# A change to a kernel

A Trainium2 kernel in raw Bass. Each change is traced through the code before it is run; then its result is given, and at the end why.

## The inputs

From the reference program:

~~~python
kernel_name = 'mk_decoder_preln_d1_seqx_r8_c8e0a4'
~~~

The reference program's inputs, by name, type and shape:

~~~text
x: float32 [32, 128, 128]
ctx_768: float32 [32, 128, 96]
L0_attn_Wh: float32 [128, 128]
L0_attn_bh: float32 [128]
L0_attn_Wq: float32 [128, 128]
L0_attn_bq: float32 [128]
L0_attn_Wk: float32 [128, 128]
L0_attn_bk: float32 [128]
L0_attn_Wv: float32 [128, 128]
L0_attn_bv: float32 [128]
L0_attn_beta: float32 [128]
L0_attn_ln_w: float32 [128]
L0_attn_ln_b: float32 [128]
L0_attn_Wo: float32 [128, 128]
L0_attn_bo: float32 [128]
L0_xattn_Wq: float32 [128, 1024]
L0_xattn_Wk: float32 [96, 1024]
L0_xattn_Wv: float32 [96, 1024]
L0_xattn_Wo: float32 [1024, 128]
L0_xattn_bo: float32 [128]
L0_ffn_gate_w: float32 [128, 8]
L0_ffn_sh_gate: float32 [128, 256]
L0_ffn_sh_up: float32 [128, 256]
L0_ffn_sh_down: float32 [256, 128]
L0_ffn_rt_gate: float32 [8, 128, 256]
L0_ffn_rt_up: float32 [8, 128, 256]
L0_ffn_rt_down: float32 [8, 256, 128]
~~~

## The kernel

This version passes the check below. Parts that the changes do not touch are left out, as marked.

~~~python
from contextlib import ExitStack
import concourse.bass as bass
from concourse import mybir
F32 = mybir.dt.float32
F32R = mybir.dt.float32r
BF16 = mybir.dt.bfloat16
I32 = mybir.dt.int32
ALU = mybir.AluOpType
ACT = mybir.ActivationFunctionType
AX = mybir.AxisListType
P = 128
class Ring:
# ... lines 13 to 16 left out
    def add(self, name, engine):
        self.index[name] = len(self.order)
        self.nth.append(self.engine.count(engine) + 1)
        self.order.append(name)
        self.engine.append(engine)
# ... lines 22 to 25 left out
    def freed(self, name):
        k = self.index[name]
        return self.emptied[self.engine[k]], self.nth[k]
# ... lines 29 to 36 left out
def decoder_layer(nc, x, ctx_in, Wh, bh, Wq, bq, Wk, bk, Wv, bv, beta, ln_w, ln_b, Wo, bo,
                  XWq, XWk, XWv, XWo, Xbo, gate_w, sh_gate, sh_up, sh_down, rt_gate, rt_up, rt_down,
                  r_scratch, routed, out):
    B, S, D = x.shape
    DE = ctx_in.shape[2]
    INNER = XWq.shape[1]
    DH = 64
    XH = INNER // DH
    AH = 16
    E, _, I = rt_gate.shape
    GB = 4
    NG = B // GB
    NC = 4
    NK = INNER // P
    EPS = 1e-5
# ... lines 52 to 59 left out
    with ctx:
        def sb(name, shape, dt=F32):
            return ctx.enter_context(nc.sbuf_tensor(name, shape, dt))
        def sem(name):
            return ctx.enter_context(nc.semaphore(name))
# ... lines 65 to 69 left out
        wo = sb("wo", [P, D])
        bq_col = sb("bq_col", [P, 1])
        b_hkv = sb("b_hkv", [P, 3 * D])
        beta_bc = sb("beta_bc", [P, D])
        lnw_bc = sb("lnw_bc", [P, D])
        lnb_bc = sb("lnb_bc", [P, D])
        bo_bc = sb("bo_bc", [P, D])
        xbo_bc = sb("xbo_bc", [P, D])
        xwq_hi = sb("xwq_hi", [P, INNER], F32R)
        xwq_lo = sb("xwq_lo", [P, INNER], F32R)
        xwk_hi = sb("xwk_hi", [DE, INNER], F32R)
        xwk_lo = sb("xwk_lo", [DE, INNER], F32R)
        xwv_hi = sb("xwv_hi", [DE, INNER], F32R)
        xwv_lo = sb("xwv_lo", [DE, INNER], F32R)
        xwo = sb("xwo", [P, NK, D])
        xin = sb("xin", [P, 2, GB, D])
# ... lines 86 to 91 left out
        xn = sb("xn", [P, GB, D])
        xnT = sb("xnT", [P, GB * S])
        qsT = sb("qsT", [P, GB * S])
        hkv = sb("hkv", [P, GB, 3 * D + AH])
        kvm = sb("kvm", [P, GB, KVW])
        rden1 = sb("rden1", [P, GB, AH])
        attn = sb("attn", [P, GB, D])
        hw = sb("hw", [P, GB, D])
# ... lines 100 to 105 stand in the diff
        rstd = sb("rstd", [P, 3, GB])
        qT = sb("qT", [P, 2, NK, 2 * S])
        kT = sb("kT", [P, 2, NK, 2 * S])
# ... lines 109 to 115 left out
        gate = sb("gate", [P, E])
        sh_gu = sb("sh_gu", [P, 2 * I])
        sh_dn = sb("sh_dn", [P, I // P, D])
        before = sb("before", [P, P], BF16)
# ... lines 120 to 123 left out
        st3 = sb("st3", [P, GB, 6])
        mv3 = sb("mv3", [P, 2, GB, 2])
        var3 = sb("var3", [P, GB])
# ... lines 127 to 149 left out
        part = sb("part", [1, E, E])
# ... lines 151 to 159 left out
        rawq = prob[:, 0, 0:INNER]
        rawk = prob[0:DE, 0, INNER:2 * INNER]
        rawv = prob[0:DE, 1, 0:INNER]
# ... lines 163 to 174 left out
        act4T = carve(2, I)
        yo = probT[:, 0, 0:RING * D].rearrange("p (a b) -> p a b", a=RING)
        bank = [ctx.enter_context(nc.psum_tensor(f"bank{i}", [P, 512], F32)) for i in range(8)]
# ... lines 178 to 183 stand in the diff
        wr_in = sem("routed_weights_landed")
        x_in = [sem("x_landed_even"), sem("x_landed_odd")]
        c_in = [sem("ctx_landed_even"), sem("ctx_landed_odd")]
        consts = sem("constants_ready")
# ... lines 188 to 194 stand in the diff
        k_sig = sem("k_sigmoid")
        hi_in = [sem("ctxT_high_part"), sem("x1T_high_part")]
        gate_in = sem("gate_terms")
        x1_in = sem("x1_ready")
        x1b_in = sem("x1_and_bias_ready")
        chain = sem("dve_chain")
        s_ready = sem("scores_ready")
        max_done = sem("row_max_done")
        exp_done = sem("exp_done")
# ... lines 204 to 210 stand in the diff
        oh_in = sem("onehot_ready")
        tanh_in = sem("gate_tanh")
        act_in = sem("ffn_activation")
# ... lines 214 to 231 left out
        at_copied = sem("activation_turned_copied")
        dn_ready = sem("down_ready")
        y_done = sem("y_done")
# ... lines 235 to 261 stand in the diff
                    "turn gated": [(10, "act")], "output": [(11, "dve")], "turn context": [(13, "dve")],
                    "turn x1": [(12, "dve")]}
        F_BANKS = {"turn h": [("h", "act")], "logits": [("l", "dve")],
# ... lines 265 to 273 stand in the diff
            for b in range(NC):
                if live(n):
                    r1.add(("T", n, b), "act")
# ... lines 277 to 283 stand in the diff
                    r1.add(("out", n - 1), "dve")
                if b == 2 and live(n):
                    r1.add(("PV", n, 0), "act")
                for g, step in steps_at(PE_S1, S1_AT, n, b):
                    for u, engine in S1_BANKS[step]:
                        r2.add((g, u), engine)
                for g, step in steps_at(PE_F, F_AT, n, b):
# ... lines 291 to 297 stand in the diff
        @block.sync
        def _(sp):
            def load_x(g):
                sp.dma_start(xin[:, g % 2], x[GB * g:GB * g + GB].rearrange("b s d -> s b d"))\
                    .then_inc(x_in[g % 2], 16)
# ... lines 303 to 322 stand in the diff
            sp.dma_start(sh_dn[:], sh_down.rearrange("(k p) n -> p k n", p=P)).then_inc(wm_in, 16)
            sp.wait_ge(consts, CONSTS)
            sp.dma_start(routed[E * REGION:E * REGION + P, :], blank[:]).then_inc(blank_in, 16)
            for g in range(2, NG):
                sp.wait_ge(x1_in, g - 1)
                load_x(g)
                sp.wait_ge(*r2.made((g - 2, 13)))
                load_ctx(g)
            sp.wait_ge(s_ready, 4 * B)
            gu_v = rt_gu.rearrange("p (e c) -> p e c", e=E)
            sp.dma_start(gu_v[:, :, 0:I], rt_gate.rearrange("e h i -> h e i")).then_inc(wr_in, 16)
            sp.dma_start(gu_v[:, :, I:], rt_up.rearrange("e h i -> h e i")).then_inc(wr_in, 16)
            sp.dma_start(rt_dn.rearrange("p (k n) -> p k n", n=D),
                         rt_down.rearrange("e (k p) n -> p (e k) n", p=P)).then_inc(wr_in, 16)
            sp.wait_ge(table, 1)
            for e in range(E):
                tail = sp.value_load(tail_i[0:1, e:e + 1], min_val=e * REGION, max_val=e * REGION + TOKENS)
                sp.dma_start(routed[bass.ds(tail, P), :], blank[:]).then_inc(blank_in, 16)
            sp.wait_ge(blank_in, 16 * (E + 1))
            sp.wait_ge(routed_in[0], 16 * B // 2)
            sp.wait_ge(routed_in[1], 16 * B // 2)
            sp.wait_ge(table, TABLE_CHAIN)
            for j in range(TILES):
                if j >= RING:
                    sp.wait_ge(out_in[j % RING], 16 * (j // RING))
                first_row = sp.value_load(row_tab[0:1, j:j + 1], min_val=0, max_val=E * REGION)
                sp.dma_start(rec[:, j % RING, :], routed[bass.ds(first_row, P), :]).then_inc(rec_in[j % RING], 16)
        @block.gpsimd
# ... lines 351 to 369 stand in the diff
                    nc.gpsimd.tensor_tensor(hb[:], hkv[:, :, 0:D], spread(lnb_bc[:], 1, GB), ALU.mult)\
                        .then_inc(gate_in, 1)
                if step == "rstd of attention":
                    rstd_of(1, g)
                if step == "rstd of x1":
                    rstd_of(2, g)
                if step == "residual":
# ... lines 377 to 390 stand in the diff
                        pool.wait_ge(routed_in[g % 2], 16 * GB * (g // 2))
                    pool.wait_ge(score_in, g + 1)
                    nc.gpsimd.tensor_tensor(record[:, g % 2, :, 0:D], h3[:], spread(score[:, 1], 2, D), ALU.mult)\
# ... lines 394 to 405 left out
            def norm_probs(m, c):
# ... lines 407 to 409 left out
                nc.gpsimd.tensor_tensor(view, view, spread(rden[:, m % 2, c * NC:(c + 1) * NC], 2, S), ALU.mult)\
                    .then_inc(norm_done, 1)
            nc.gpsimd.memset(neg_half[:], -0.5).then_inc(consts, 1)
            nc.gpsimd.memset(ident[:], 0.0).then_inc(consts, 1)
            pool.wait_ge(consts, 2)
# ... lines 415 to 431 stand in the diff
            pool.wait_ge(consts, CONSTS_S1 + 1)
            nc.gpsimd.affine_select(out=before[:], in_=before[:], compare_op=ALU.is_gt, fill=0.0, base=0,
                                    pattern=[[1, P]], channel_multiplier=-1).then_inc(consts, 1)
            nc.gpsimd.memset(ones16[:], 1.0).then_inc(consts, 1)
            ramp = dict(channel_multiplier=0, allow_small_or_imprecise_dtypes=True)
            nc.gpsimd.iota(expert_m[:], [[0, GB], [1, E]], base=-E, **ramp).then_inc(consts, 1)
            nc.gpsimd.iota(next_row[:], [[REGION, E]], base=0, **ramp).then_inc(consts, 1)
            nc.gpsimd.memset(blank[:, 0:2 * D], 0.0).then_inc(consts, 1)
            nc.gpsimd.iota(blank[:, 2 * D:].bitcast(I32), [[0, 1]], base=TOKENS, channel_multiplier=1)\
                .then_inc(consts, 1)
            s1(0, "rstd of attention")
            nc.gpsimd.iota(region[:], [[REGION, E]], base=0, **ramp).then_inc(consts, 1)
            nc.gpsimd.iota(steps[:], [[0, E], [P, TOKENS // P]], base=0, **ramp).then_inc(consts, 1)
            nc.gpsimd.iota(tile_no[:], [[1, TILES], [0, E]], base=0, **ramp).then_inc(consts, 1)
            nc.gpsimd.iota(tile_off[:], [[P, TILES]], base=0, **ramp).then_inc(consts, 1)
            nc.gpsimd.memset(upto[:], 1.0).then_inc(consts, 1)
# ... lines 448 to 454 stand in the diff
                        norm_probs(n, 2)
                        norm_probs(n, 3)
                    if b == 2 and live(n + 1):
                        norm_probs(n + 1, 0)
                        norm_probs(n + 1, 1)
                    for g, step in steps_at(POOL_S1, S1_AT, n, b):
                        if g > 0 or step not in EARLY:
                            s1(g, step)
                    for g, step in steps_at(POOL_F, F_AT, n, b):
# ... lines 464 to 474 left out
        def _(dve):
            linked = [0]
            def link(ins):
                ins.then_inc(chain, 1)
                linked[0] += 1
                dve.wait_ge(chain, linked[0])
            def stats_of(k, src):
                for b in range(GB):
                    last = nc.vector.bn_stats(stats[:, k, b, :], src[:, b, :])
# ... lines 484 to 490 stand in the diff
            def s1(g, step):
# ... lines 492 to 497 stand in the diff
                        if u == 1 and g > 0:
                            dve.wait_ge(gate_in, g)
                        nc.vector.tensor_tensor(hkv[:, u - 1, 0:3 * D], ps[:, 0:3 * D], b_hkv[:], ALU.add)\
                            .then_inc(r2.emptied["dve"], 1)
                if step == "mask":
                    for u in (6, 7):
                        ps = made(r2, (g, u))
                        for j in range(2):
                            last = nc.vector.tensor_tensor(kvm[:, 2 * (u - 6) + j, :],
                                                           ps[:, j * KVW:(j + 1) * KVW], head_mask[:], ALU.mult)
                        last.then_inc(r2.emptied["dve"], 1)
                if step == "attention":
                    for u in (8, 9):
# ... lines 511 to 513 left out
                        link(nc.vector.reciprocal(rden1[:, b0:b0 + 2, :], v[:, :, D:KVW]))
                        for j in range(2):
                            last = nc.vector.tensor_tensor(
                                attn[:, b0 + j, :].rearrange("p (m h) -> p m h", h=AH),
                                v[:, j, 0:D].rearrange("p (m h) -> p m h", h=AH),
                                spread(rden1[:, b0 + j, :], 1, D // AH), ALU.mult)
                        last.then_inc(r2.emptied["dve"], 1)
                    dve.wait_ge(*r2.freed((g, 9)))
                    stats_of(1, attn)
                if step == "gating, first half":
                    dve.wait_ge(stat_in[1], g + 1)
                    dve.wait_ge(gate_in, g + 1)
                    for b in range(GB):
                        last = nc.vector.scalar_tensor_tensor(out=attn[:, b, :], in0=attn[:, b, :],
                                                              scalar=mv[:, 1, b, 0:1], in1=hw[:, b, :],
                                                              op0=ALU.subtract, op1=ALU.mult)
                    link(last)
                if step == "gating, second half":
                    dve.wait_ge(rstd_in[1], g + 1)
                    for b in range(GB):
                        last = nc.vector.scalar_tensor_tensor(out=attn[:, b, :], in0=attn[:, b, :],
                                                              scalar=rstd[:, 1, b:b + 1], in1=hb[:, b, :],
                                                              op0=ALU.mult, op1=ALU.add)
                    last.then_inc(normed[1], 1)
                if step == "x1":
# ... lines 539 to 544 stand in the diff
                    dve.wait_ge(*r2.freed((g, 11)))
                    nc.vector.scalar_tensor_tensor(out=x1[:], in0=x1[:], scalar=0.0, in1=xin[:, g % 2],
# ... lines 547 to 552 stand in the diff
                    nc.vector.tensor_tensor(ctxT_lo[:, g % 2], ps[0:DE, :], ctxT_hi[:, g % 2].bitcast(F32),
                                            ALU.subtract).then_inc(r2.emptied["dve"], 1)
                if step == "x1^T low":
                    ps = made(r2, (g, 12))
                    dve.wait_ge(hi_in[1], g + 1)
                    nc.vector.tensor_tensor(xn2T_lo[:, g % 2], ps[:], xn2T_hi[:, g % 2].bitcast(F32),
                                            ALU.subtract).then_inc(r2.emptied["dve"], 1)
            def ffn(g, step):
                if step == "normalise":
                    dve.wait_ge(rstd3_in, g + 1)
                    for b in range(GB):
                        last = nc.vector.tensor_scalar(h3[:, b, :], x2[:, g % 2, b, :], mv3[:, g % 2, b, 0:1],
                                                       rstd3[:, b:b + 1], ALU.subtract, ALU.mult)
                    last.then_inc(h3_in, 1)
                if step == "route":
# ... lines 568 to 573 left out
                    dve.wait_ge(*r2.freed((g, "l")))
                    link(nc.vector.tensor_tensor(found[:], found[:], expert_m[:], ALU.mult))
                    link(nc.vector.tensor_reduce(pick[:], found[:], AX.X, ALU.min))
                    nc.vector.tensor_tensor(onehot[:], expert_m[:], spread(pick[:], 2, E), ALU.is_equal)\
                        .then_inc(oh_in, 1)
                if step in ("activate 0", "activate 1"):
# ... lines 580 to 582 left out
                    nc.vector.scalar_tensor_tensor(out=act3[:, k, :], in0=tanh3[:], scalar=1.0, in1=gps[:],
                                                   op0=ALU.add, op1=ALU.mult).then_inc(r2.emptied["dve"], 1)
                    ups = made(r2, (g, f"u{k}"))
                    dve.wait_ge(*r2.freed((g, f"g{k}")))
                    nc.vector.scalar_tensor_tensor(out=act3[:, k, :], in0=act3[:, k, :], scalar=0.5, in1=ups[:],
                                                   op0=ALU.mult, op1=ALU.mult).then_inc(r2.emptied["dve"], 1)
                if step == "rows":
# ... lines 590 to 597 left out
                    link(nc.vector.tensor_tensor(rank[:], rank[:], onehot[:], ALU.mult))
                    link(nc.vector.tensor_reduce(row_f[:], rank[:], AX.X, ALU.add))
# ... lines 600 to 602 left out
                if step == "shared":
# ... lines 604 to 606 left out
                    nc.vector.tensor_tensor(record[:, g % 2, :, D:2 * D], ps[:].rearrange("p (b n) -> p b n", n=D),
                                            x2[:, g % 2], ALU.add).then_inc(r2.emptied["dve"], 1)
                    dve.wait_ge(*r2.freed((g, "d")))
# ... lines 610 to 619 left out
            def empty_qk(part, pair, i):
                ps = made(r1, (part, pair, i))
                dst = qT if part == "q" else kT
                nc.vector.tensor_copy(dst[:, pair % 2, 2 * i:2 * i + 2, :],
                                      ps[:].rearrange("p (k n) -> p k n", k=2)).then_inc(r1.emptied["dve"], 1)
            def empty_v(m, half):
                ps = made(r1, ("v", m, half))
                nc.vector.tensor_copy(V[:, m % 2, half * 512:(half + 1) * 512], ps[:])\
                    .then_inc(r1.emptied["dve"], 1)
            def residual(m):
                g, b = m // GB, m % GB
                ps = made(r1, ("out", m))
                dve.wait_ge(x1b_in, g + 1)
                nc.vector.tensor_tensor(x2[:, g % 2, b, :], ps[:, 0:D], x1b[:, g % 3, b, :], ALU.add)\
# ... lines 634 to 640 stand in the diff
                    ins.then_inc(table, 1)
                    count[0] += 1
                    dve.wait_ge(table, count[0])
                next_link(nc.vector.tensor_tensor(cnt[:], next_row[0:1, :], region[:], ALU.subtract))
                next_link(nc.vector.tensor_tensor(over[:], spread(cnt[:], 2, TOKENS // P), steps[:], ALU.is_gt))
                next_link(nc.vector.tensor_reduce(ntiles[:], over[:], AX.X, ALU.add))
                next_link(nc.vector.tensor_tensor(part[:], spread(ntiles[:], 1, E), upto[:], ALU.mult))
                next_link(nc.vector.tensor_reduce(tiles_to[:], part[:], AX.X, ALU.add))
                next_link(nc.vector.tensor_tensor(passed[:], spread(tiles_to[:], 1, TILES), tile_no[:], ALU.is_le))
                next_link(nc.vector.tensor_reduce(t_expert[:], passed[:], AX.X, ALU.add))
                next_link(nc.vector.tensor_tensor(before_t[:], passed[:], spread(ntiles[:], 1, TILES), ALU.mult))
                next_link(nc.vector.tensor_reduce(t_first[:], before_t[:], AX.X, ALU.add))
                next_link(nc.vector.scalar_tensor_tensor(out=t_row[:], in0=t_first[:], scalar=-float(P),
                                                         in1=tile_off[:], op0=ALU.mult, op1=ALU.add))
                next_link(nc.vector.scalar_tensor_tensor(out=t_row[:], in0=t_expert[:], scalar=float(REGION),
                                                         in1=t_row[:], op0=ALU.mult, op1=ALU.add))
# ... lines 657 to 659 left out
            for n in range(FIRST, LAST + 1):
                for b in range(NC):
# ... lines 662 to 664 left out
                        reciprocal(n + 1, 0)
                    if b % 2 == 0 and live(n + 1):
                        row_max(n + 1, b)
# ... lines 668 to 692 stand in the diff
                        if g == 0 and step == "route":
                            dve.wait_ge(consts, CONSTS)
                        ffn(g, step)
                        if g == NG - 1 and step == "rows":
                            dve.wait_ge(*r2.freed((g, "k")))
                            nc.vector.tensor_copy(tail_i[:], next_row[0:1, :]).then_inc(table, 1)
                            tile_table()
            def activate(j):
# ... lines 701 to 704 left out
                nc.vector.scalar_tensor_tensor(out=act4[:, j % 2], in0=tanh4[:, j % 2], scalar=1.0, in1=ps[:, 0:I],
                                               op0=ALU.add, op1=ALU.mult).then_inc(act_half, 1)
                dve.wait_ge(act_half, j + 1)
                nc.vector.scalar_tensor_tensor(out=act4[:, j % 2], in0=act4[:, j % 2], scalar=0.5,
                                               in1=ps[:, I:2 * I], op0=ALU.mult, op1=ALU.mult)\
                    .then_inc(act_done, 1)
            def finish(j):
# ... lines 712 to 714 left out
                nc.vector.tensor_tensor(yo[:, j % RING, :], bank[6 + j % 2][:, 0:D], rec[:, j % RING, D:2 * D],
                                        ALU.add).then_inc(y_done, 1)
# ... lines 717 to 722 left out
        def _(act):
# ... lines 724 to 726 left out
            def s1(g, step):
                if step == "copy x^T":
                    nc.scalar.copy(xnT[:], made(r2, (g, 0))[:]).then_inc(r2.emptied["act"], 1)
                if step == "sigmoids":
                    ps = made(r2, (g, 5))
                    if g == 0:
                        act.wait_ge(w_in, 16 * 5)
                    nc.scalar.activation(qsT[:], ps[:], ACT.Sigmoid, bias=bq_col[:]).then_inc(r2.emptied["act"], 1)
                    act.wait_ge(*r2.freed((g, 4)))
                    nc.scalar.activation(hkv[:, :, D:2 * D], hkv[:, :, D:2 * D], ACT.Sigmoid).then_inc(k_sig, 1)
                if step == "copy gated^T":
                    nc.scalar.copy(gT[:], made(r2, (g, 10))[:]).then_inc(r2.emptied["act"], 1)
                if step == "context high":
                    nc.scalar.copy(ctxT_hi[:, g % 2], made(r2, (g, 13))[0:DE, :]).then_inc(hi_in[0], 1)
                if step == "x1^T high":
                    nc.scalar.copy(xn2T_hi[:, g % 2], made(r2, (g, 12))[:]).then_inc(hi_in[1], 1)
            def ffn(g, step):
                if step == "copy h^T":
                    nc.scalar.copy(h3T[:], made(r2, (g, "h"))[:]).then_inc(r2.emptied["act"], 1)
# ... lines 746 to 760 left out
            def empty_T(m, c):
                nc.scalar.copy(probT[:, m % 2, c * 512:(c + 1) * 512], made(r1, ("T", m, c))[:])\
                    .then_inc(r1.emptied["act"], 1)
            def empty_PV(m, j):
                nc.scalar.copy(oT[:, m % 2, j * 512:(j + 1) * 512], made(r1, ("PV", m, j))[:])\
                    .then_inc(r1.emptied["act"], 1)
            def empty_qk(part, pair, i):
                ps = made(r1, (part, pair, i))
                dst = qT if part == "q" else kT
                nc.scalar.copy(dst[:, pair % 2, 2 * i:2 * i + 2, :],
                               ps[:].rearrange("p (k n) -> p k n", k=2)).then_inc(r1.emptied["act"], 1)
            bc = lambda v: v.partition_broadcast(P)
            act.dma_start(b_hkv[:, 0:D], bc(bh)).then_inc(wb_in, 16)
# ... lines 774 to 806 stand in the diff
                if j < TILES:
                    act.wait_ge(ft_ready, j + 1)
                    nc.scalar.copy(recT[:, j % 2], bank[j % 2][:, 0:P]).then_inc(ft_copied, 1)
# ... lines 810 to 815 left out
                if 0 <= j - 2 < TILES:
# ... lines 817 to 819 left out
                    nc.scalar.copy(act4T[:, j % 2], bank[4 + j % 2][:, 0:I]).then_inc(at_copied, 1)
        @block.tensor
        def _(pe):
            def claim(ring, name):
                tenant = ring.tenant(name)
                if tenant is not None:
                    pe.wait_ge(*ring.freed(tenant))
                return ring.bank(name)
            def turned(g, u, src, wide=D):
                ps = claim(r2, (g, u))
                for b in range(GB):
                    last = pe.transpose(ps[0:wide, b * S:(b + 1) * S], src[:, b, 0:wide], ident[:])
                last.then_inc(r2.ready, 1)
            def s1(g, step):
                if step == "turn x":
                    pe.wait_ge(normed[0], g + 1)
                    turned(g, 0, xn)
                if step in ("project first pair", "project second pair"):
                    pe.wait_ge(*r2.freed((g, 0)))
                    for u in ((1, 2) if step == "project first pair" else (3, 4)):
# ... lines 840 to 844 left out
                if step == "k^T v":
# ... lines 846 to 853 left out
                if step == "q k^T v":
                    for u in (8, 9):
                        ps = claim(r2, (g, u))
                        pe.wait_ge(*r2.freed((g, u - 2)))
# ... lines 858 to 862 left out
                if step == "turn gated":
                    pe.wait_ge(normed[1], g + 1)
                    turned(g, 10, attn)
                if step == "output":
# ... lines 867 to 873 stand in the diff
                    last.then_inc(r2.ready, 1)
                if step == "turn context":
                    pe.wait_ge(c_in[g % 2], 16 * (g // 2 + 1))
# ... lines 877 to 883 stand in the diff
                    turned(g, "h", h3)
                if step == "logits":
                    ps = claim(r2, (g, "l"))
                    pe.wait_ge(*r2.freed((g, "h")))
                    if g == 0:
                        pe.wait_ge(wm_in, 16 * 4)
                    for b in range(GB):
                        last = pe.matmul(ps[:, b * E:(b + 1) * E], h3T[:, b * S:(b + 1) * S], gate[:],
                                         start=True, stop=True)
                    last.then_inc(r2.ready, 1)
                if step in ("gate and up 0", "gate and up 1"):
# ... lines 895 to 911 left out
                if step == "down":
                    ps = claim(r2, (g, "d"))
                    pe.wait_ge(*r2.freed((g, "u1")))
                    for b in range(GB):
                        for k in range(I // P):
                            last = pe.matmul(ps[:, b * D:(b + 1) * D], act3[:, k, b * S:(b + 1) * S], sh_dn[:, k, :],
                                             start=(k == 0), stop=(k == I // P - 1))
                    last.then_inc(r2.ready, 1)
# ... lines 920 to 927 stand in the diff
                    for half in range(2):
                        rows = slice(DH * half, DH * half + DH)
                        last = pe.matmul(bank[half][:, i * S:(i + 1) * S], qT[rows, pair % 2, 4 * j + i, cols],
                                         kT[rows, pair % 2, 4 * j + i, cols], start=True, stop=True)
                        if i == 3:
                            last.then_inc(s_ready, 1)
            def turn_probs(m, c):
                ps = claim(r1, ("T", m, c))
# ... lines 936 to 939 left out
                last.then_inc(r1.ready, 1)
            def prob_v(m, j):
                ps = claim(r1, ("PV", m, j))
                pe.wait_ge(*r1.freed(("v", m, j)))
                pe.wait_ge(*r1.freed(("T", m, 2 * j + 1)))
# ... lines 945 to 948 left out
                                         V[:, m % 2, h * DH:(h + 1) * DH], probT[:, m % 2, p * S:(p + 1) * S],
                                         start=True, stop=True)
                last.then_inc(r1.ready, 1)
# ... lines 952 to 957 stand in the diff
                last.then_inc(r1.ready, 1)
            def product3(ps, w_hi_, w_lo_, t_hi, t_lo):
# ... lines 960 to 962 left out
            def make_qk(part, pair, i):
                ps = claim(r1, (part, pair, i))
                g = pair // 2
                cols = slice((pair % 2) * 2 * S, (pair % 2) * 2 * S + 2 * S)
# ... lines 967 to 973 stand in the diff
                    if part == "q":
                        last = product3(dst, xwq_hi[:, w], xwq_lo[:, w], xn2T_hi[:, g % 2, cols],
                                        xn2T_lo[:, g % 2, cols])
                    else:
                        last = product3(dst, xwk_hi[:, w], xwk_lo[:, w], ctxT_hi[:, g % 2, cols],
                                        ctxT_lo[:, g % 2, cols])
                last.then_inc(r1.ready, 1)
            def make_v(m, half):
                ps = claim(r1, ("v", m, half))
                g, b = m // GB, m % GB
                keys, cols = slice(b * S, (b + 1) * S), slice(half * 512, (half + 1) * 512)
                if m == 0:
                    pe.wait_ge(w_lo, 3)
                product3(ps[:], ctxT_hi[:, g % 2, keys], ctxT_lo[:, g % 2, keys], xwv_hi[:, cols], xwv_lo[:, cols])\
                    .then_inc(r1.ready, 1)
            pe.wait_ge(consts, CONSTS_FIRST)
            for n in range(FIRST, LAST + 1):
                for b in range(NC):
# ... lines 992 to 997 left out
                    if qk_of(n, b):
                        make_qk(*qk_of(n, b))
# ... lines 1000 to 1005 left out
                    for g, step in steps_at(PE_S1, S1_AT, n, b):
                        if g == 0 and step == "project first pair":
# ... lines 1008 to 1013 left out
            pe.wait_ge(*r2.freed((NG - 1, "d")))
# ... lines 1015 to 1069 left out
~~~

## The check

Each version is built for the chip and then run in the instruction-level simulator with its race detector on. The run must end, and the outputs must be finite and agree with the reference within bounds. A version can fail by a data race, a semaphore race, a deadlock, NaN or inf, wrong values, a read of memory that it has not written, or a refusal by the build. The simulator fills memory that was never written with NaN and refuses most reads of bytes that still belong to an earlier tile.

## Change 1, to the kernel above

~~~diff
--- before.py
+++ after.py
@@ -100,6 +100,7 @@
         hb = sb("hb", [P, GB, D])
         gT = sb("gT", [P, GB * S])
         x1 = sb("x1", [P, GB, D])
+        x1n = sb("x1n", [P, GB, D])
         stats = sb("stats", [P, 3, GB, 6])
         mv = sb("mv", [P, 3, GB, 2])
         var_eps = sb("var_eps", [P, 3, GB])
@@ -178,6 +179,7 @@
         w_in = sem("s1_weights_landed")
         wx_in = [sem("cross_q_weights_landed"), sem("cross_k_weights_landed"), sem("cross_v_weights_landed")]
         wo_in = sem("output_weights_landed")
+        xwo_in = sem("cross_output_weights_landed")
         wb_in = sem("bias_rows_landed")
         wl_in = sem("norm_and_output_rows_landed")
         wm_in = sem("ffn_weights_landed")
@@ -188,7 +190,6 @@
         w_hi = sem("cross_weights_high_part")
         w_lo = sem("cross_weights_low_part")
         stat_in = [sem("stats_of_x"), sem("stats_of_attention"), sem("stats_of_x1")]
-        eps_in = [sem("var_of_x"), sem("var_of_attention"), sem("var_of_x1")]
         rstd_in = [sem("rstd_of_x"), sem("rstd_of_attention"), sem("rstd_of_x1")]
         centred = [sem("x_centred"), sem("x1_centred")]
         normed = [sem("x_normalised"), sem("attention_gated"), sem("x1_normalised")]
@@ -204,7 +205,6 @@
         rec_done = sem("reciprocal_done")
         norm_done = sem("probabilities_normalised")
         x2_in = sem("x2_statistics")
-        eps3 = sem("ffn_var")
         rstd3_in = sem("ffn_rstd")
         h3_in = sem("ffn_normalised")
         top_in = sem("top_logit")
@@ -235,27 +235,29 @@
         r1 = Ring(bank[2:6], sem("r1_made"), {"act": sem("r1_emptied_act"), "dve": sem("r1_emptied_dve")})
         r2 = Ring(bank[6:8], sem("r2_made"), {"act": sem("r2_emptied_act"), "dve": sem("r2_emptied_dve")})
         FIRST, LAST = -7, B + GB
-        S1_AT = [-7, -5] + [GB * g - 7 for g in range(2, NG)]
+        S1_AT = [FIRST] + [GB * g - 6 for g in range(1, NG)]
         F_AT = [GB * g + GB for g in range(NG)]
         PE_S1 = {(0, 2): "turn x", (0, 3): "project first pair", (1, 0): "project second pair",
                  (1, 1): "project q", (1, 2): "k^T v", (1, 3): "q k^T v", (2, 2): "turn gated",
-                 (2, 3): "output", (3, 0): "turn context", (3, 2): "turn x1"}
+                 (2, 0): "turn context", (2, 3): "output", (3, 2): "turn x1"}
         ACT_S1 = {(0, 2): "copy x^T", (1, 1): "sigmoids", (2, 2): "copy gated^T",
-                  (3, 0): "context high", (3, 2): "x1^T high"}
+                  (2, 0): "context high", (3, 2): "x1^T high"}
         DVE_S1 = {(0, 0): "stats of x", (0, 3): "first pair", (1, 0): "second pair", (1, 2): "mask",
                   (1, 3): "attention", (2, 0): "gating, first half", (2, 1): "gating, second half",
-                  (2, 3): "x1", (3, 0): "context low", (3, 2): "x1^T low"}
+                  (2, 1.5): "context low", (2, 3): "x1", (3, 2): "x1^T low"}
         POOL_S1 = {(0, 0): "rstd of x", (0, 1): "normalise x", (1, 1): "gate terms",
-                   (1, 3): "rstd of attention", (2, 3): "rstd of x1", (3, 0): "residual",
-                   (3, 1): "normalise x1"}
+                   (1, 3): "rstd of attention", (2, 3): "rstd of x1", (3, 0): "normalise x1",
+                   (3, 1): "residual"}
         PE_F = {(1, 0): "turn h", (1, 1): "logits", (1, 2): "gate and up 0", (1, 3): "rank",
                 (3, 0): "gate and up 1", (4, 1): "down"}
         ACT_F = {(1, 0): "copy h^T", (1, 1): "score", (1, 2): "tanh 0", (3, 0): "tanh 1"}
         DVE_F = {(0, 3): "normalise", (1, 1): "route", (1, 2): "activate 0", (1, 3): "rows",
                  (3, 0): "activate 1", (4, 1): "shared"}
         POOL_F = {(0, 2): "rstd", (2, 0): "record", (4, 2): "scatter"}
+        MOVED = {(1, "stats of x"): (-4, 3), (1, "rstd of x"): (-4, 2), (1, "normalise x"): (-4, 3)}
         def steps_at(table_, starts, n, b):
-            return [(g, table_[n - a, b]) for g, a in enumerate(starts) if (n - a, b) in table_]
+            return [(g, step) for g, a in enumerate(starts) for (slot, beat), step in table_.items()
+                    if MOVED.get((g, step), (a + slot, int(beat))) == (n, b)]
         S1_BANKS = {"turn x": [(0, "act")], "project first pair": [(1, "dve"), (2, "dve")],
                     "project second pair": [(3, "dve"), (4, "dve")], "project q": [(5, "act")],
                     "k^T v": [(6, "dve"), (7, "dve")], "q k^T v": [(8, "dve"), (9, "dve")],
@@ -265,9 +267,13 @@
                    "gate and up 0": [("g0", "dve"), ("u0", "dve")], "rank": [("k", "dve")],
                    "gate and up 1": [("g1", "dve"), ("u1", "dve")], "down": [("d", "dve")]}
         def qk_of(n, i):
-            part = "q" if n % 2 else "k"
+            if n == -4:
+                return "k", 0, i
+            part = "k" if n % 2 else "q"
             pair = (n + 3) // 2 if n % 2 else (n + 2) // 2
-            return (part, pair, i) if 0 <= pair < B // 2 else None
+            return (part, pair, i) if (part == "k") <= pair < B // 2 else None
+        def qk_engine(n, i):
+            return "act" if i % 2 or n == -4 else "dve"
         def live(m):
             return 0 <= m < B
         for n in range(FIRST, LAST + 1):
@@ -277,7 +283,7 @@
                 if b % 2 and live(n + 1):
                     r1.add(("v", n + 1, b // 2), "dve")
                 if qk_of(n, b):
-                    r1.add(qk_of(n, b), "act" if b % 2 else "dve")
+                    r1.add(qk_of(n, b), qk_engine(n, b))
                 if b == 0 and live(n - 1):
                     r1.add(("PV", n - 1, 1), "act")
                 if b == 1 and live(n - 1):
@@ -291,7 +297,8 @@
                     for u, engine in F_BANKS[step]:
                         r2.add((g, u), engine)
         CONSTS_FIRST = 3
-        CONSTS_S1 = CONSTS_FIRST + 2 + D // AH + 1
+        CONSTS_BIAS = CONSTS_FIRST + 3
+        CONSTS_S1 = CONSTS_BIAS + D // AH
         CONSTS = CONSTS_S1 + 13
         TABLE_CHAIN = 14
         block = ctx.enter_context(nc.Block())
@@ -303,20 +310,25 @@
             def load_ctx(g):
                 sp.dma_start(ctx_nat[:, g % 2], ctx_in[GB * g:GB * g + GB].rearrange("b s d -> s b d"))\
                     .then_inc(c_in[g % 2], 16)
+            bc = lambda v: v.partition_broadcast(P)
             load_x(0)
             sp.dma_start(wkvh[:, 0:D], Wh).then_inc(w_in, 16)
             sp.dma_start(wkvh[:, D:2 * D], Wk).then_inc(w_in, 16)
             sp.dma_start(wkvh[:, 2 * D:], Wv).then_inc(w_in, 16)
             sp.dma_start(wq[:], Wq).then_inc(w_in, 16)
             sp.dma_start(bq_col[:], bq.rearrange("(p o) -> p o", o=1)).then_inc(w_in, 16)
+            sp.dma_start(rawk, XWk).then_inc(wx_in[0], 16)
+            sp.dma_start(lnw_bc[:], bc(ln_w)).then_inc(wl_in, 16)
+            sp.dma_start(lnb_bc[:], bc(ln_b)).then_inc(wl_in, 16)
+            sp.dma_start(wo[:], Wo).then_inc(wo_in, 16)
+            sp.dma_start(rawq, XWq).then_inc(wx_in[1], 16)
+            load_ctx(0)
+            sp.dma_start(bo_bc[:], bc(bo)).then_inc(wl_in, 16)
+            sp.dma_start(xbo_bc[:], bc(Xbo)).then_inc(wl_in, 16)
+            sp.dma_start(rawv, XWv).then_inc(wx_in[2], 16)
             load_x(1)
-            sp.dma_start(wo[:], Wo).then_inc(wo_in, 16)
-            load_ctx(0)
-            sp.dma_start(rawq, XWq).then_inc(wx_in[0], 16)
-            sp.dma_start(rawk, XWk).then_inc(wx_in[1], 16)
-            sp.dma_start(rawv, XWv).then_inc(wx_in[2], 16)
             load_ctx(1)
-            sp.dma_start(xwo[:], XWo.rearrange("(j p) n -> p j n", p=P)).then_inc(wo_in, 16)
+            sp.dma_start(xwo[:], XWo.rearrange("(j p) n -> p j n", p=P)).then_inc(xwo_in, 16)
             sp.dma_start(gate[:], gate_w).then_inc(wm_in, 16)
             sp.dma_start(sh_gu[:, 0:I], sh_gate).then_inc(wm_in, 16)
             sp.dma_start(sh_gu[:, I:], sh_up).then_inc(wm_in, 16)
@@ -351,19 +363,19 @@
         def _(pool):
             def rstd_of(k, g):
                 pool.wait_ge(stat_in[k], g + 1)
-                nc.gpsimd.tensor_scalar(var_eps[:, k], mv[:, k, :, 1], EPS, None, ALU.add).then_inc(eps_in[k], 1)
-                pool.wait_ge(eps_in[k], g + 1)
                 nc.gpsimd.tensor_tensor(rstd[:, k], var_eps[:, k], neg_half[:], ALU.pow).then_inc(rstd_in[k], 1)
             def normalise(dst, src, k, c, g):
                 pool.wait_ge(rstd_in[k], g + 1)
                 nc.gpsimd.tensor_tensor(dst, src, spread(mv[:, k, :, 0], 2, D), ALU.subtract).then_inc(centred[c], 1)
-                pool.wait_ge(centred[c], g + 1)
+                pool.wait_ge(centred[c], g)
                 nc.gpsimd.tensor_tensor(dst, dst, spread(rstd[:, k], 2, D), ALU.mult).then_inc(normed[k], 1)
             def s1(g, step):
                 if step == "rstd of x":
                     rstd_of(0, g)
-                if step == "normalise x":
+                if step == "normalise x" and g > 0:
                     normalise(xn[:], xin[:, g % 2], 0, 0, g)
+                if step == "normalise x1" and g > 0:
+                    normalise(x1n[:], x1[:], 2, 1, g)
                 if step == "gate terms":
                     pool.wait_ge(*r2.freed((g, 4)))
                     nc.gpsimd.tensor_tensor(hw[:], hkv[:, :, 0:D], spread(lnw_bc[:], 1, GB), ALU.mult)
@@ -377,14 +389,9 @@
                     pool.wait_ge(x1_in, g + 1)
                     nc.gpsimd.tensor_tensor(x1b[:, g % 3], x1[:], spread(xbo_bc[:], 1, GB), ALU.add)\
                         .then_inc(x1b_in, 1)
-                if step == "normalise x1":
-                    pool.wait_ge(x1b_in, g + 1)
-                    normalise(x1[:], x1[:], 2, 1, g)
             def ffn(g, step):
                 if step == "rstd":
-                    pool.wait_ge(x2_in, GB * (g + 1))
-                    nc.gpsimd.tensor_scalar(var3[:], mv3[:, g % 2, :, 1], EPS, None, ALU.add).then_inc(eps3, 1)
-                    pool.wait_ge(eps3, g + 1)
+                    pool.wait_ge(x2_in, g + 1)
                     nc.gpsimd.tensor_tensor(rstd3[:], var3[:], neg_half[:], ALU.pow).then_inc(rstd3_in, 1)
                 if step == "record":
                     if g >= 2:
@@ -415,17 +422,16 @@
             nc.gpsimd.affine_select(out=ident[:], in_=ident[:], compare_op=ALU.not_equal, fill=1.0, base=0,
                                     pattern=[[-1, P]], channel_multiplier=1).then_inc(consts, 1)
             s1(0, "rstd of x")
-            s1(0, "normalise x")
             nc.gpsimd.memset(hkv[:, :, 3 * D:], 1.0).then_inc(consts, 1)
             nc.gpsimd.memset(head_mask[:], 0.0).then_inc(consts, 1)
+            pool.wait_ge(wb_in, 16 * 4)
+            nc.gpsimd.tensor_tensor(b_hkv[:, 0:D], b_hkv[:, 0:D], beta_bc[:], ALU.add).then_inc(consts, 1)
             hm = head_mask[:].rearrange("p (m h) -> p m h", h=AH)
             for d in range(D // AH):
-                pool.wait_ge(consts, CONSTS_FIRST + 2 + d)
+                pool.wait_ge(consts, CONSTS_BIAS - 1 if d == 0 else CONSTS_BIAS + d)
                 nc.gpsimd.affine_select(out=hm, in_=hm, compare_op=ALU.not_equal, fill=1.0, base=-AH * d,
                                         pattern=[[0, KVW // AH], [-1, AH]], channel_multiplier=1)\
                     .then_inc(consts, 1)
-            pool.wait_ge(wb_in, 16 * 4)
-            nc.gpsimd.tensor_tensor(b_hkv[:, 0:D], b_hkv[:, 0:D], beta_bc[:], ALU.add).then_inc(consts, 1)
             pool.wait_ge(wl_in, 16 * 4)
             s1(0, "gate terms")
             nc.gpsimd.memset(before[:], 1.0).then_inc(consts, 1)
@@ -448,7 +454,7 @@
             pool.wait_ge(consts, CONSTS - 1)
             nc.gpsimd.affine_select(out=upto[:], in_=upto[:], compare_op=ALU.is_ge, fill=0.0, base=0,
                                     pattern=[[1, E], [-1, E]], channel_multiplier=0).then_inc(consts, 1)
-            EARLY = ("rstd of x", "normalise x", "gate terms", "rstd of attention")
+            EARLY = ("rstd of x", "gate terms", "rstd of attention")
             for n in range(FIRST, LAST + 1):
                 for b in range(NC):
                     if b == 0 and live(n):
@@ -484,7 +490,14 @@
                 link(last)
                 for b in range(GB):
                     last = nc.vector.bn_aggr(mv[:, k, b, :], stats[:, k, b, :])
-                last.then_inc(stat_in[k], 1)
+                link(last)
+                nc.vector.tensor_scalar(var_eps[:, k], mv[:, k, :, 1], EPS, None, ALU.add).then_inc(stat_in[k], 1)
+            def normalise_first(dst, src, k):
+                dve.wait_ge(rstd_in[k], 1)
+                for b in range(GB):
+                    last = nc.vector.tensor_scalar(dst[:, b, :], src[:, b, :], mv[:, k, b, 0:1], rstd[:, k, b:b + 1],
+                                                   ALU.subtract, ALU.mult)
+                last.then_inc(normed[k], 1)
             def made(ring, name):
                 dve.wait_ge(*ring.made(name))
                 return ring.bank(name)
@@ -492,6 +505,9 @@
                 if step == "stats of x":
                     dve.wait_ge(x_in[g % 2], 16 * (g // 2 + 1))
                     stats_of(0, xin[:, g % 2])
+                    if g == 0:
+                        dve.wait_ge(consts, CONSTS_FIRST)
+                        normalise_first(xn, xin[:, 0], 0)
                 if step in ("first pair", "second pair"):
                     for u in ((1, 2) if step == "first pair" else (3, 4)):
                         ps = made(r2, (g, u))
@@ -539,6 +555,8 @@
                     ps = made(r2, (g, 11))
                     if g == 0:
                         dve.wait_ge(wl_in, 16 * 4)
+                    else:
+                        dve.wait_ge(x1b_in, g)
                     t = ps[:].rearrange("p (b n) -> p b n", n=D)
                     nc.vector.tensor_tensor(x1[:], t, spread(bo_bc[:], 1, GB), ALU.add)\
                         .then_inc(r2.emptied["dve"], 1)
@@ -547,6 +565,8 @@
                                                    op0=ALU.max, op1=ALU.add).then_inc(x1_in, 1)
                     dve.wait_ge(x1_in, g + 1)
                     stats_of(2, x1)
+                    if g == 0:
+                        normalise_first(x1n, x1, 2)
                 if step == "context low":
                     ps = made(r2, (g, 13))
                     dve.wait_ge(hi_in[0], g + 1)
@@ -634,7 +654,9 @@
                     .then_inc(r1.emptied["dve"], 1)
                 dve.wait_ge(*r1.freed(("out", m)))
                 link(nc.vector.bn_stats(st3[:, b, :], x2[:, g % 2, b, :]))
-                nc.vector.bn_aggr(mv3[:, g % 2, b, :], st3[:, b, :]).then_inc(x2_in, 1)
+                link(nc.vector.bn_aggr(mv3[:, g % 2, b, :], st3[:, b, :]))
+                if b == GB - 1:
+                    nc.vector.tensor_scalar(var3[:], mv3[:, g % 2, :, 1], EPS, None, ALU.add).then_inc(x2_in, 1)
             def tile_table():
                 count = [1]
                 def next_link(ins):
@@ -668,25 +690,27 @@
                         row_max(n + 1, b + 1)
                     if b % 2 and live(n + 1):
                         empty_v(n + 1, b // 2)
-                    if b % 2 == 0 and qk_of(n, b):
+                    if qk_of(n, b) and qk_engine(n, b) == "dve":
                         empty_qk(*qk_of(n, b))
                     if b == 1 and live(n - 1):
                         residual(n - 1)
-                    if n == FIRST + 1 and b == 0:
+                    if (n, b) == (FIRST + 1, 1):
                         dve.wait_ge(w_hi, 1)
+                        nc.vector.tensor_tensor(xwk_lo[:], rawk, xwk_hi[:].bitcast(F32), ALU.subtract)\
+                            .then_inc(w_lo, 1)
+                    if (n, b) == (FIRST + 2, 2):
+                        dve.wait_ge(w_hi, 2)
                         nc.vector.scalar_tensor_tensor(out=xwq_lo[:], in0=rawq, scalar=DH ** -0.5,
                                                        in1=xwq_hi[:].bitcast(F32), op0=ALU.mult,
                                                        op1=ALU.subtract).then_inc(w_lo, 1)
-                    if n == FIRST + 2 and b == 0:
-                        dve.wait_ge(w_hi, 2)
-                        nc.vector.tensor_tensor(xwk_lo[:], rawk, xwk_hi[:].bitcast(F32), ALU.subtract)\
-                            .then_inc(w_lo, 1)
-                    if n == FIRST + 3 and b == 0:
+                    if (n, b) == (FIRST + 3, 1):
                         dve.wait_ge(w_hi, 3)
                         nc.vector.tensor_tensor(xwv_lo[:], rawv, xwv_hi[:].bitcast(F32), ALU.subtract)\
                             .then_inc(w_lo, 1)
                     for g, step in steps_at(DVE_S1, S1_AT, n, b):
                         if g == 0 and step == "first pair":
+                            dve.wait_ge(consts, CONSTS_BIAS)
+                        if g == 0 and step == "mask":
                             dve.wait_ge(consts, CONSTS_S1)
                         s1(g, step)
                     for g, step in steps_at(DVE_F, F_AT, n, b):
@@ -774,33 +798,29 @@
             act.dma_start(b_hkv[:, D:2 * D], bc(bk)).then_inc(wb_in, 16)
             act.dma_start(b_hkv[:, 2 * D:], bc(bv)).then_inc(wb_in, 16)
             act.dma_start(beta_bc[:], bc(beta)).then_inc(wb_in, 16)
-            act.dma_start(lnw_bc[:], bc(ln_w)).then_inc(wl_in, 16)
-            act.dma_start(lnb_bc[:], bc(ln_b)).then_inc(wl_in, 16)
-            act.dma_start(bo_bc[:], bc(bo)).then_inc(wl_in, 16)
-            act.dma_start(xbo_bc[:], bc(Xbo)).then_inc(wl_in, 16)
             for n in range(FIRST, LAST + 1):
                 for b in range(NC):
                     if live(n):
                         empty_T(n, b)
                     if live(n + 1):
                         exp_chunk(n + 1, b)
-                    if b % 2 and qk_of(n, b):
+                    if qk_of(n, b) and qk_engine(n, b) == "act":
                         empty_qk(*qk_of(n, b))
                     if b == 0 and live(n - 1):
                         empty_PV(n - 1, 1)
                     if b == 2 and live(n):
                         empty_PV(n, 0)
-                    if n == FIRST + 1 and b == 0:
+                    for g, step in steps_at(ACT_S1, S1_AT, n, b):
+                        s1(g, step)
+                    if (n, b) == (FIRST, 3):
                         act.wait_ge(wx_in[0], 16)
+                        nc.scalar.copy(xwk_hi[:], rawk).then_inc(w_hi, 1)
+                    if (n, b) == (FIRST + 1, 2):
+                        act.wait_ge(wx_in[1], 16)
                         nc.scalar.mul(xwq_hi[:], rawq, DH ** -0.5).then_inc(w_hi, 1)
-                    if n == FIRST + 2 and b == 0:
-                        act.wait_ge(wx_in[1], 16)
-                        nc.scalar.copy(xwk_hi[:], rawk).then_inc(w_hi, 1)
-                    if n == FIRST + 3 and b == 0:
+                    if (n, b) == (FIRST + 2, 3):
                         act.wait_ge(wx_in[2], 16)
                         nc.scalar.copy(xwv_hi[:], rawv).then_inc(w_hi, 1)
-                    for g, step in steps_at(ACT_S1, S1_AT, n, b):
-                        s1(g, step)
                     for g, step in steps_at(ACT_F, F_AT, n, b):
                         ffn(g, step)
             for j in range(TILES + 2):
@@ -867,7 +887,7 @@
                     ps = claim(r2, (g, 11))
                     pe.wait_ge(*r2.freed((g, 10)))
                     if g == 0:
-                        pe.wait_ge(wo_in, 16 * 2)
+                        pe.wait_ge(wo_in, 16)
                     for b in range(GB):
                         last = pe.matmul(ps[:, b * D:(b + 1) * D], gT[:, b * S:(b + 1) * S], wo[:],
                                          start=True, stop=True)
@@ -877,7 +897,7 @@
                     turned(g, 13, ctx_nat[:, g % 2], DE)
                 if step == "turn x1":
                     pe.wait_ge(normed[2], g + 1)
-                    turned(g, 12, x1)
+                    turned(g, 12, x1n)
             def ffn(g, step):
                 if step == "turn h":
                     pe.wait_ge(h3_in, g + 1)
@@ -920,8 +940,10 @@
             def scores(m, j):
                 pair, cols = m // 2, slice((m % 2) * S, (m % 2) * S + S)
                 if j == 0 and m % 2 == 0:
-                    pe.wait_ge(*r1.freed(("k", pair, 2)))
-                    pe.wait_ge(*r1.freed(("k", pair, 3)))
+                    pe.wait_ge(*r1.freed(("q", pair, 2)))
+                    pe.wait_ge(*r1.freed(("q", pair, 3)))
+                    if m == 0:
+                        pe.wait_ge(*r1.freed(("k", pair, 3)))
                 if 2 * m + j > 0:
                     pe.wait_ge(exp_done, NC * m + 2 * j)
                 for i in range(4):
@@ -952,6 +974,8 @@
             def out_product(m):
                 ps = claim(r1, ("out", m))
                 pe.wait_ge(*r1.freed(("PV", m, 1)))
+                if m == 0:
+                    pe.wait_ge(xwo_in, 16)
                 for k in range(NK):
                     last = pe.matmul(ps[:, 0:D], oT[:, m % 2, k * S:(k + 1) * S], xwo[:, k, :],
                                      start=(k == 0), stop=(k == NK - 1))
@@ -967,7 +991,7 @@
                 if i == 0:
                     pe.wait_ge(*r2.freed((g, 12 if part == "q" else 13)))
                     if pair == 0:
-                        pe.wait_ge(w_lo, 1 if part == "q" else 2)
+                        pe.wait_ge(w_lo, 1 if part == "k" else 2)
                 for c in range(2):
                     w = slice((2 * i + c) * P, (2 * i + c + 1) * P)
                     dst = ps[:, c * 2 * S:(c + 1) * 2 * S]
~~~

### Trace

1. The diff, in order:
   - Adds `x1n`. Adds `xwo_in`; drops `eps_in` and `eps3`.
   - Moves `S1_AT` and the S1 step tables and adds `MOVED`; `steps_at` becomes a search.
   - `qk_of` swaps q and k; pair 0 of k goes to n=-4, and `qk_engine` is added.
   - Adds `CONSTS_BIAS`.
   - Reorders the SP loads and the `wx_in` indices.
   - Pool: removes the eps adds, shifts the `centred` wait, makes normalise start at g=1, moves the `b_hkv` add earlier.
   - DVE: computes `var_eps` and `var3`, adds `normalise_first`, a wait on `x1b_in`, new weight beats and constants waits.
   - ACT: weight beats move after the S1 steps.
   - PE: new waits on `wo_in`, `xwo_in`, `w_lo` and the score operands; "turn x1" reads `x1n`.

2. Constants count. `neg_half`, the `ident` memset and its select give 3. The `hkv` ones, the `head_mask` memset and the `b_hkv` add give 4, 5, 6 = `CONSTS_BIAS`. With D//AH = 8, the selects give 7 to 14 = `CONSTS_S1`. Select d=0 waits 5 (the mask memset); d=1 waits 7 (the select before it). The `before` memset is 15 = `CONSTS_S1 + 1`, and the last select is 27 = `CONSTS`. Can 5 be met by the sixth increment with the memset unfinished? The Trainium skill calls GpSimd's queue FIFO, with each core starting the next instruction after finishing its own share, and completion needing all eight cores; the sixth cannot finish before the fifth. "first pair" waits 6, which also covers the ones in `hkv`; "mask" waits 14.

3. Does DVE's early normalise deadlock with Pool? For g=0, DVE raises `stat_in[0]` to 1. Pool's `s1(0, "rstd of x")` waits for 1 and raises `rstd_in[0]`; DVE then writes `xn` and raises `normed[0]`. Pool reaches that step without waiting on PE. For x1, DVE waits `rstd_in[2]` at (-5,3). Pool's early work needs freed (0,4) and `stat_in[1]`, both raised earlier by DVE. No cycle.

4. Variance path. `link(last)` waits for the last `bn_aggr` before `tensor_scalar(var_eps...)`, whose increment releases Pool. `var3` reads four slots of `mv3`; each `bn_aggr` is linked, and `x2_in` now rises once per group, matching `pool.wait_ge(x2_in, g + 1)`. Can DVE overwrite `var3` early? DVE's "normalise" of the group waits `rstd3_in` before the next group's residuals. For `var_eps[:, 1]`, "gating, second half" waits `rstd_in[1]`.

5. `pool.wait_ge(centred[c], g)` looks short by one. Pool skips g=0, so g=1 makes the first increment and waits for 1; g=2 makes the second and waits for 2. The last trip has NG-1 increments and waits for NG-1. The count is exact.

6. Shared buffers across groups.
   - `xn`: Pool's write at g=1 follows its gate terms wait on freed (0,4), hence PE's "turn x" of group 0.
   - `x1n`: Pool's first write waits `rstd_in[2]` at 2, so follows DVE's x1 of group 1, itself after DVE waited for made (0,12).
   - `x1`: DVE at g≥1 waits `x1b_in` at g. Pool's residual raises that after its normalise, whose only `x1` reader was waited for through `centred[1]`. `mv[:, 2]` is covered by the same wait.
   - `normed[0]` and `normed[2]` take one DVE increment, then Pool's, ordered by `stat_in` reaching 2.

7. Schedule in steady state. S1 slots 0 to 3 fall on n mod 4 = 2, 3, 0, 1. At 1, ring r2 takes h, l, 12, g0, u0, k; at 2: 0, 1, 2; at 3: 3, 4, g1, u1, 5, 6, 7, 8, 9; at 0: 13, d, 10, 11. DVE empties l, 12, g0, u0, k, then 1, 2, 3, 4, g1, u1, 6 to 9, 13, d, 11, in the same order. At n mod 4 = 0, beat 1, `int(1.5)` puts "context low" there, and S1 precedes F, so 13 is emptied before d. ACT empties h, 0, 5, 10 in order.

8. Do two banks stall? u0's tenant is 12, emptied by "x1^T low" ahead of "activate 0", needing only ACT's "x1^T high", ahead of "tanh 0". The tenant of 10 is 13, of 11 is d, of g1 is 3, of 5 is g1: each is freed by a step that does not need the claimant. PE lines 1008 to 1013 are left out, so the F call's place there is not printed.

9. q and k. n=-4 makes k pair 0 four times on ACT; n=-3 gives pair 0, excluded by `True <= 0`. n=-2 is q pair 0, n=-1 k pair 1, n=0 q pair 1. `scores(0)` at n=-1 waits for q's last two banks and k's last. Later pairs: k is emptied one n before q on the same two engines, so q's counts imply k's. Group g's k starts at n=4g-3, after "context low" at 4g-4; q at 4g-2, after "x1^T low" at 4g-3. kT slots recur at n=2p-3, after the scores of m=2p-3 at n=2p-4.

10. Weights. `wx_in[0]` is now rawk, 1 is rawq, 2 is rawv; ACT raises `w_hi` in the order k, q, v, and DVE raises `w_lo` to 1, 2, 3 likewise. `make_qk` waits 1 for k, 2 for q; `make_v` waits 3. ACT converts at (-7,3), (-6,2), (-5,3); DVE follows at (-6,1), (-5,2), (-4,1), with no wait back. The raw bytes alias `prob`; exp runs from n=-1, after DVE's maxima, hence after these reads.

11. Loads. `wl_in` still collects four DMAs, waited at 64. `wo` is alone on `wo_in`, waited at 16; `xwo` on its own semaphore before `out_product(0)`. `x1n` costs 2 KiB per partition if S=D=128.

12. `MOVED` places g=1 "stats of x" at (-4,3) on DVE, rstd at (-4,2) and normalise at (-4,3) on Pool. Does Pool at (-4,2) block DVE before (-4,3)? DVE's "x1^T low" at (-4,2) needs `normed[2]` at 1, raised by DVE itself. No cycle.

13. No fault follows from the printed lines. The riskiest new access is DVE's rewrite of `x1` while Pool still reads it; `dve.wait_ge(x1b_in, g)` with the `centred[1]` wait closes it. The forecast is a pass, with the remaining doubt on unprinted lines and slot order.

Verdict before the run: it passes the check (chance of passing: 85 in 100).

### Result

The version passed the check. It also gave the right result on a Trainium2 chip.

## Why change 1 passed

A near version deadlocked:

~~~text
DeadlockException: Deadlock detected!
simulate(): machine quiescent with 31 timeline(s) still parked — deadlock:
  core 0 I-1011: parked on SemWait { wait: SyncWait { sync_type: semaphore, id: 138, ant_name: Some("reciprocal_done"), wait_mode: sem_ge_imm, wait_value: Some(19), wait_reg: None }, receive_overhead_ns: 35 }
  core 0 I-2246: parked on SemWait { wait: SyncWait { sync_type: semaphore, id: 188, ant_name: Some("r2_emptied_dve"), wait_mode: sem_ge_imm, wait_value: Some(49), wait_reg: None }, receive_overhead_ns: 11 }
[cut]
~~~

From that version to this one:

~~~diff
--- before.py
+++ after.py
@@ -245,5 +245,5 @@
         DVE_S1 = {(0, 0): "stats of x", (0, 3): "first pair", (1, 0): "second pair", (1, 2): "mask",
                   (1, 3): "attention", (2, 0): "gating, first half", (2, 1): "gating, second half",
-                  (2, 2): "context low", (2, 3): "x1", (3, 2): "x1^T low"}
+                  (2, 1.5): "context low", (2, 3): "x1", (3, 2): "x1^T low"}
         POOL_S1 = {(0, 0): "rstd of x", (0, 1): "normalise x", (1, 1): "gate terms",
                    (1, 3): "rstd of attention", (2, 3): "rstd of x1", (3, 0): "normalise x1",
@@ -257,6 +257,6 @@
         MOVED = {(1, "stats of x"): (-4, 3), (1, "rstd of x"): (-4, 2), (1, "normalise x"): (-4, 3)}
         def steps_at(table_, starts, n, b):
-            return [(g, step) for g, a in enumerate(starts) for at, step in table_.items()
-                    if MOVED.get((g, step), (a + at[0], at[1])) == (n, b)]
+            return [(g, step) for g, a in enumerate(starts) for (slot, beat), step in table_.items()
+                    if MOVED.get((g, step), (a + slot, int(beat))) == (n, b)]
         S1_BANKS = {"turn x": [(0, "act")], "project first pair": [(1, "dve"), (2, "dve")],
                     "project second pair": [(3, "dve"), (4, "dve")], "project q": [(5, "act")],
~~~

The riskiest place is the order in which DVE empties ring r2 when S1 slot 2 meets F slot 4. PE claims 13 at beat 0 ("turn context") and `d` at beat 1 ("down"). `freed` is a count per engine, so `d` is freed only once 13 has been emptied as well. The entry `(2, 1.5): "context low"` with `int(beat)` puts that step in beat 1. The DVE loop runs S1 steps before F steps, so 13 is emptied before "shared" empties `d`.

The near version had `(2, 2): "context low"`. "shared" then ran first and reached `dve.wait_ge(*r2.freed((g, "d")))`, a count that includes an increment DVE itself issues only later, in beat 2.

The message's 49 fits. At n = 8 the DVE emptyings are 33 for S1 groups 0 to 2, 8 for group 3 (1 to 4 and 6 to 9), and 6 for F group 0. That makes 47, so 13 is the 48th and `d` the 49th. With `d` emptied first the count stops at 48. I-2246 is likely this DVE wait, though PE's claim of 11 waits for the same value; the message does not name the engine. The `reciprocal_done` wait is likely a consequence, because DVE has stopped.

The deciding rule comes from the code: where `freed` is a count per engine, each engine has to empty its own banks in ring order.

The trace in hindsight. The forecast was right. Step 7 decided it: "S1 precedes F, so 13 is emptied before d" is the order whose reversal hung the near version. It does not quote the `freed((g, "d"))` wait inside "shared" that turns the reversal into a self-wait. In step 9 the place of `scores(0)` at n=-1 rests on left-out lines. Step 8 leaves open the F call's place in the left-out PE lines; the passing run settles that this order does not hang, and the chip gave the right result.

To carry over. When steps of a schedule that share a counting ring are moved, list the claim order and each engine's emptying order beat by beat, ties within a beat included. A wait on a freed count must not include an increment that the same engine issues later.
